# A change to a kernel

A Trainium2 kernel in Tile for eight cores. Each change is traced through the code before it is run; then its result is given, and at the end why.

## The inputs

From the reference program:

~~~python
kernel_name = 'mk_hybrid_d1_jaxref_r8_28cec6'
~~~

The reference program's inputs, by name, type and shape, before any split over the cores:

~~~text
L0_attn_a_x: bfloat16 [4, 512, 256]
L0_attn_a_w_y: bfloat16 [256, 256]
L0_attn_a_b_y: bfloat16 [256]
L0_attn_a_w_x: bfloat16 [256, 256]
L0_attn_a_b_x: bfloat16 [256]
L0_attn_a_conv_w: bfloat16 [4, 256]
L0_attn_a_conv_b: bfloat16 [256]
L0_attn_a_a_param: bfloat16 [256]
L0_attn_a_w_ig: bfloat16 [256, 256]
L0_attn_a_b_ig: bfloat16 [256]
L0_attn_a_w_ag: bfloat16 [256, 256]
L0_attn_a_b_ag: bfloat16 [256]
L0_attn_a_w_out: bfloat16 [256, 256]
L0_attn_a_b_out: bfloat16 [256]
L0_attn_b_wq: bfloat16 [256, 256]
L0_attn_b_wk: bfloat16 [256, 256]
L0_attn_b_wv: bfloat16 [256, 256]
L0_attn_b_tau: bfloat16 [1]
L0_attn_b_nu: bfloat16 [1]
L0_ffn_gate_w: bfloat16 [16, 256]
L0_ffn_w1: bfloat16 [16, 256, 176]
L0_ffn_w2: bfloat16 [16, 176, 256]
L0_ffn_sw1: bfloat16 [1, 256, 176]
L0_ffn_sw2: bfloat16 [1, 176, 256]
~~~

## The kernel

This version passes the check below. Parts that the changes do not touch are left out, as marked.

~~~python
from concourse import mybir, bass
from concourse.libnrt import (
    PhysicalAddress,
    get_dma_mask_from_physical,
    logical_to_physical_core_id,
    TRN2_NUM_CORES_PER_NODE as NODE,
)
from concourse.masks import make_identity
ACT = mybir.ActivationFunctionType
ALU = mybir.AluOpType
AX = mybir.AxisListType
F32 = mybir.dt.float32
BF = mybir.dt.bfloat16
ALL = [list(range(8))]
# ... lines 15 to 21 left out
    }
_PHYS = {}
def _phys(node_id):
    if node_id not in _PHYS:
        _PHYS[node_id] = [logical_to_physical_core_id(l, node_id, trn_type="TRN2") for l in range(NODE)]
    return _PHYS[node_id]
def arms(tc):
    for arm in tc.SwitchCoreId([mybir.EngineType.Pool], n=2 * NODE):
        phys = _phys(arm.node_id_4 & 1)
        l = phys.index(arm.pa.phys)
        first = l - l % 8
        yield l % 8, arm.pa.phys, phys[first:first + 8]
def mask_of(src, dst, n, taken=0):
    free = get_dma_mask_from_physical(src, dst) & ~taken
    es = [e for e in range(16) if free >> e & 1][:n]
    assert len(es) == n
    return sum(1 << e for e in es)
def transfer(out, in_, dst, mask, sem):
    pa = PhysicalAddress.from_phys(dst)
    return bass.RemoteDMATransfer(
        dma_engine_mask=mask,
        srcs=[in_],
        dsts=[bass.Dst(out, rid=pa.rid, pnc=pa.pnc, write_sem=sem)],
    )
def kernel(tc, ins, outs):
    nc = tc.nc
    A = lambda n: ins["L0_attn_a_" + n]
    B = lambda n: ins["L0_attn_b_" + n]
    Fn = lambda n: ins["L0_ffn_" + n]
    out = outs[0]
    V, S, G, T = nc.vector, nc.scalar, nc.gpsimd, nc.tensor
    import contextlib
# ... lines 54 to 62 stand in the diff
            return ps.tile([128, 1024], F32, tag="big", name=name)
        def sm(name="sm"):
            return ps.tile([128, 512], F32, tag="sm", name=name)
# ... lines 66 to 72 stand in the diff
        wx = tl([128, 2, 256], BF, "wx")
        nc.scalar.dma_start(out=wx[:], in_=A("w_x")[:, :].rearrange("(p c) l -> p c l", c=2))
        vecs = tl([128, 4, 2], BF, "vecs")
        def ldvec(i, n):
            nc.sync.dma_start(out=vecs[:, i, :], in_=A(n)[:].rearrange("(p c) -> p c", c=2))
        ldvec(0, "a_param")
        cwb = tl([128, 4, 256], BF, "cwb")
        nc.scalar.dma_start(out=cwb[:], in_=A("conv_w")[:, :].partition_broadcast(128))
        wy = tl([128, 2, 256], BF, "wy")
        nc.sync.dma_start(out=wy[:], in_=A("w_y")[:, :].rearrange("(p c) l -> p c l", c=2))
        cw4 = tl([4, 256], BF, "cw4")
        bxb = tl([4, 256], BF, "bxb")
        brow = tl([5, 256], BF, "brow")
        nc.sync.dma_start(out=cw4[:], in_=A("conv_w")[:, :])
        nc.sync.dma_start(out=bxb[:], in_=A("b_x")[:].partition_broadcast(4))
        ldvec(3, "b_y")
        wig = tl([128, 2, 256], BF, "wig")
        wag = tl([128, 2, 256], BF, "wag")
        nc.sync.dma_start(out=wag[:], in_=A("w_ag")[:, :].rearrange("(p c) l -> p c l", c=2))
        nc.sync.dma_start(out=brow[4:5, :], in_=A("conv_b")[:].partition_broadcast(1))
# ... lines 93 to 98 stand in the diff
        nc.sync.dma_start(out=wo[:], in_=A("w_out")[:, :].rearrange("(p c) l -> p c l", c=2))
        bo = tl([1, 256], BF, "bo")
        nc.sync.dma_start(out=bo[:], in_=A("b_out")[:].partition_broadcast(1))
        wqkv = tl([128, 3, 256], BF, "wqkv")
        for i, n in enumerate(["wq", "wk"]):
            for j in range(2):
                nc.sync.dma_start(out=wqkv[64 * j:64 * j + 64, i, :], in_=B(n)[:, :].rearrange("(g i r) d -> i g r d", g=2, i=2)[j])
        nc.sync.dma_start(out=wqkv[:, 2, :], in_=B("wv")[:, :])
        w1 = tl([128, 17, 2, 176], BF, "w1")
        w1d = Fn("w1")
# ... lines 109 to 117 stand in the diff
        nc.sync.dma_start(out=w2[0:48, 23, :], in_=Fn("sw2")[0, 128:176, :])
        for g in range(4):
            for q in range(4):
# ... lines 121 to 128 stand in the diff
        hsrc = tl([128, 2], F32, "hsrc")
        V.memset(hsrc[:, 0:1], 1.0)
        V.memset(hsrc[:, 1:2], 0.0)
        epst = tl([128, 1], F32, "epst")
        V.memset(epst[:], EPS)
        one23 = tl([128, 1], F32, "one23")
        V.memset(one23[:], 1.0 + 2.0 ** -23)
        lnh = tl([128, 1], F32, "lnh")
        V.memset(lnh[:], float(-0.6931471805599453))
        tiny = tl([128, 1], F32, "tiny")
        V.memset(tiny[:], 2.0 ** -63)
        e8 = tl([128, 1], F32, "e8")
        V.memset(e8[:], 1e-8)
        z256 = tl([128, 256], F32, "z256")
        V.memset(z256[:], 0.0)
        hsnd = tl([128, 2, 2], F32, "hsnd")
        V.memset(hsnd[:, 1], 0.0)
        hal = tl([128, 2, 2, 3], BF, "hal")
        V.memset(hal[:, 1], 0.0)
        gs8 = tl([128, 2, 8], F32, "gs8")
        V.memset(gs8[:, :, 4:8], -9.0)
# ... lines 150 to 156 stand in the diff
        warm(11)
        hm = tl([128, 1], F32, "hm")
        with tc.collective(replica_groups=ALL, shared_outs=[hm[:]], sems=1, alternate_barrier_sems=True) as cc:
            for r, me, chip in arms(tc):
                cc.remote_dma_fused([transfer(hm[:], hsrc[:, r % 2:r % 2 + 1], chip[r ^ 1], mask_of(me, chip[r ^ 1], 4), cc.sems[0].sem)])
            mrow = tl([5, 256], BF, "mrow")
            G.memset(mrow[:], 1.0)
            G.affine_select(out=mrow[:, 0:3], in_=mrow[:, 0:3], pattern=[[1, 3]], compare_op=ALU.is_ge, fill=0.0, base=-3, channel_multiplier=1)
            ones = tl([1, 128], BF, "ones")
            G.memset(ones[:], 1.0)
            cc.wait_inc(cc.sems[0], 4, acquire=[hm[:]])
        row = lambda x, b: x[b] if isinstance(x, list) else x[:, b, :]
        def stats2(xin, st, mv):
            for b in range(2):
                V.bn_stats(out=st[:, b, :], in_=row(xin, b))
            for b in range(2):
                V.bn_aggr(out=mv[:, b, :], in_=st[:, b, :])
        def stats(xin, b, st, mv):
            V.bn_stats(out=st[:, b, :], in_=xin[:, b, :])
            V.bn_aggr(out=mv[:, b, :], in_=st[:, b, :])
        def rstd(mv, rs, sl):
            S.activation(out=rs[:, sl], in_=mv[:, sl, 1], func=ACT.Ln, bias=epst[:])
            S.activation(out=rs[:, sl], in_=rs[:, sl], func=ACT.Exp, scale=-0.5)
        def center(xin, xn, mv, rs, b):
            V.tensor_scalar(out=xn[:, b, :], in0=row(xin, b), scalar1=mv[:, b, 0:1], scalar2=rs[:, b:b + 1], op0=ALU.subtract, op1=ALU.mult)
        def lnt():
            return (wk_.tile([128, 2, 6], F32, name="st"), wk_.tile([128, 2, 2], F32, name="mv"),
                    wk_.tile([128, 2], F32, name="rs"), wk_.tile([128, 2, 256], BF, name="xn"))
        def transpose_b(xn, pt, b):
            for c in range(2):
                T.transpose(out=pt[:, c * 256 + b * 128:c * 256 + (b + 1) * 128], in_=V_(xn[:, b, :])[:, c], identity=ident[:])
        ptv = lambda pt: pt[:, 0:512].rearrange("p (c b t) -> p c b t", c=2, b=2)
        st, mv, rs, xn = lnt()
        stats2(x0, st, mv)
        ap_ = vecs[:, 0, :]
        spa = tl([128, 2], F32, "spa")
        rstd(mv, rs, slice(0, 2))
        S.activation(out=spa[:], in_=ap_, func=ACT.Abs)
# ... lines 195 to 219 stand in the diff
        G.affine_select(out=tri[:], in_=tri[:], pattern=[[1, 128]], compare_op=ALU.is_ge, fill=0.0, base=0, channel_multiplier=-1)
        qkv = tl([128, 4, 24, 32], BF, "qkv")
# ... lines 222 to 227 stand in the diff
        def pack(copy, g):
            for c in range(2):
# ... lines 230 to 242 stand in the diff
        V.tensor_scalar(out=hb[:], in0=vecs[:, 1:3, :], scalar1=0.5, scalar2=None, op0=ALU.mult)
# ... lines 244 to 280 stand in the diff
        nx = tl([128, 2, 256], F32, "nx")
        hh = tl([128, 2, 256], F32, "hh")
        ca = tl([128, 2, 256], F32, "ca")
# ... lines 284 to 306 stand in the diff
        h0 = tl([128, 2], F32, "h0")
        with tc.collective(replica_groups=ALL, shared_outs=[h0[:]], sems=1, alternate_barrier_sems=True) as cc:
            for r, me, chip in arms(tc):
                cc.remote_dma_fused([transfer(h0[:], hsnd[:, r % 2], chip[r ^ 1], mask_of(me, chip[r ^ 1], 4), cc.sems[0].sem)])
# ... lines 311 to 326 stand in the diff
        warm(19)
        S.copy(out=gwT[:], in_=pg[:, 0:32].rearrange("p (c e) -> p c e", c=2))
        for c in range(2):
            S.copy(out=w1p[:, c, 20:22, :].rearrange("p k (q r) -> p (k q) r", r=16), in_=w1[:, 0:16, c, 160:176])
        pack(S.copy, 2)
# ... lines 332 to 337 stand in the diff
            T.matmul(out=o, lhsT=ones[:], rhs=bo[:], start=True, stop=False)
            T.matmul(out=o, lhsT=ident[:], rhs=x0[:, b, :], start=False, stop=False)
            for c in range(2):
                T.matmul(out=o, lhsT=hy[:, c, b * 128:(b + 1) * 128], rhs=wo[:, c, :], start=False, stop=False)
        for b in range(2):
            for c in range(2):
                T.matmul(out=po[b][:, 0:256], lhsT=cy[:, c, b * 128:(b + 1) * 128], rhs=wo2[:, c, :], start=False, stop=c == 1)
        warm(14, cy[:, 0, :], False)
# ... lines 346 to 360 stand in the diff
            if ch < 22:
                return w1p[:, c, ch, :]
# ... lines 363 to 379 stand in the diff
                    T.matmul(out=pg[:, b * 16:(b + 1) * 16], lhsT=xt[:, c, b * 128:(b + 1) * 128], rhs=gwT[:, c, :], start=c == 0, stop=c == 1)
            s = wk_.tile([128, 2, 16], F32, name="s")
            S.activation(out=s[:], in_=pg[:, 0:32].rearrange("p (b e) -> p b e", b=2), func=ACT.Tanh, scale=0.5)
            idle()
            def up(q):
                pw = big("pw1")
                for j in range(4):
                    ch = ORD[q * 4 + j]
                    n = 48 if ch == 23 else 128
                    for c in range(2):
                        T.matmul(out=pw[0:n, j * 256:(j + 1) * 256], lhsT=w1chunk(ch, c), rhs=xt[:, c, :], start=c == 0, stop=c == 1)
                if q > 0:
                    S.activation(out=hid[:, q * 4:q * 4 + 4, :], in_=pw[:].rearrange("p (j t) -> p j t", j=4), func=ACT.Silu)
                else:
                    S.activation(out=hid[0:48, 0, :], in_=pw[0:48, 0:256], func=ACT.Silu)
                    S.activation(out=hid[:, 1:4, :], in_=pw[:, 256:1024].rearrange("p (j t) -> p j t", j=3), func=ACT.Silu)
            sv = s[:].rearrange("p b (g i j) -> p (b g) i j", i=2, j=2)
            mx = wk_.tile([128, 8, 2], F32, name="mx")
            sp = wk_.tile([128, 8, 2], F32, name="sp")
            t1 = wk_.tile([128, 8], F32, name="t1")
            t2 = wk_.tile([128, 8], F32, name="t2")
            tp = wk_.tile([128, 2, 16], F32, name="tp")
            g8 = wk_.tile([128, 2, 8], F32, name="g8")
            m8 = wk_.tile([128, 2, 8], F32, name="m8")
            dn = wk_.tile([128, 2], F32, name="dn")
            cbm = wk_.tile([128, 2, 16], F32, name="cbm")
            V.tensor_tensor(out=mx[:], in0=sv[:, :, :, 0], in1=sv[:, :, :, 1], op=ALU.max)
            V.tensor_tensor(out=sp[:], in0=sv[:, :, :, 0], in1=sv[:, :, :, 1], op=ALU.add)
            V.tensor_scalar(out=tp[:], in0=s[:], scalar1=1.0, scalar2=None, op0=ALU.add)
            V.tensor_tensor(out=t1[:], in0=mx[:, :, 0], in1=mx[:, :, 1], op=ALU.add)
            V.tensor_tensor(out=t2[:], in0=sp[:, :, 0], in1=sp[:, :, 1], op=ALU.max)
            V.tensor_tensor(out=gs8[:, :, 0:4], in0=t1[:].rearrange("p (b g) -> p b g", b=2), in1=t2[:].rearrange("p (b g) -> p b g", b=2), op=ALU.max)
            for b in range(2):
                V.max(out=g8[:, b, :], in_=gs8[:, b, :])
            for b in range(2):
                V.scalar_tensor_tensor(out=tp[:, b, :].rearrange("p (g i) -> p g i", g=4), in0=gs8[:, b, 0:4].unsqueeze(2).to_broadcast([128, 4, 4]), scalar=g8[:, b, 1:2],
                                       in1=tp[:, b, :].rearrange("p (g i) -> p g i", g=4), op0=ALU.is_ge, op1=ALU.mult)
            for b in range(2):
                V.max(out=m8[:, b, :], in_=tp[:, b, :])
            V.scalar_tensor_tensor(out=dn[:], in0=m8[:, :, 0], scalar=2e-20, in1=m8[:, :, 1], op0=ALU.add, op1=ALU.add)
            for b in range(2):
                V.scalar_tensor_tensor(out=cbm[:, b, :], in0=tp[:, b, :], scalar=m8[:, b, 1:2], in1=tp[:, b, :], op0=ALU.is_ge, op1=ALU.mult)
            V.reciprocal(out=dn[:], in_=dn[:])
            dnb = lambda n: dn[:].unsqueeze(2).unsqueeze(3).to_broadcast([128, 2, 4, n])
            V.tensor_tensor(out=cbx[:, :, :, 0:4], in0=cbm[:].rearrange("p b (i q) -> p b q i", q=4), in1=dnb(4), op=ALU.mult)
            for i in range(2):
                V.tensor_tensor(out=cbx[:, :, :, 4 + 2 * i:6 + 2 * i], in0=cbm[:, :, 8 * i:8 * i + 8].rearrange("p b (q t) -> p b q t", t=2), in1=dnb(2), op=ALU.mult)
            for q in range(4):
                up(q)
            pct = smb("pct")
            for b in range(2):
                T.transpose(out=pct[:, b * 128:(b + 1) * 128], in_=cbx[:, b].rearrange("p q s -> p (q s)"), identity=ident[:])
            ct = wk_.tile([128, 256], BF, name="ct")
            V.tensor_copy(out=ct[:], in_=pct[:, 0:256])
            ac = accs("ac")
            def down(ks, b):
                for k in ks:
                    ch = ORD[k]
                    n = 48 if ch == 23 else 128
                    T.matmul(out=ac[b][:, 0:256], lhsT=hid[0:n, k, b * 128:(b + 1) * 128], rhs=w2[0:n, ch, :], start=k == 0, stop=k == 23)
            def weigh(lo, hi, n):
                for k in range(lo, hi):
                    V.stream_shuffle(out=cbt[:, k, :].bitcast(F32), in_=ct[:].bitcast(F32), mask=MASKS[k])
                w = cbt[:, lo:hi, :] if n == hi - lo else cbt[:, lo:hi, :].to_broadcast([128, n, 256])
                h = hid[:, 2 + 5 * lo:2 + 5 * lo + n, :]
                V.tensor_tensor(out=h, in0=h, in1=w, op=ALU.mult)
            up(4)
            down([0, 1], 0)
            down([0, 1], 1)
            up(5)
            S.preload_act_table_set("natural_log_exp_and_others")
            for g in range(4):
                weigh(g, g + 1, 5)
            weigh(4, 6, 2)
            for g in range(2):
                for b in range(2):
                    down(range(2 + 5 * g, 7 + 5 * g), b)
# ... lines 457 to 463 stand in the diff
            V.tensor_tensor(out=x2[:, b, :], in0=p, in1=x1[:, b, :], op=ALU.add)
            stats(x2, b, l2[0], l2[1])
            rstd(l2[1], l2[2], slice(b, b + 1))
            center(x2, l2[3], l2[1], l2[2], b)
# ... lines 468 to 477 stand in the diff
            x_ = tl([128, 2, 2, 128], BF, "xa%d" % b)
            xa.append(x_)
            with tc.collective(replica_groups=ALL, shared_outs=[x_[:]], sems=1, alternate_barrier_sems=True) as cc:
                for r, me, chip in arms(tc):
                    m1 = mask_of(me, chip[r ^ 1], 8)
                    m2 = mask_of(me, me, 8, m1)
# ... lines 484 to 489 stand in the diff
        for b in range(2):
            pq = big("pq")
            for hf in range(2):
                for c in range(2):
                    T.matmul(out=pq[:, hf * 512:hf * 512 + 256], lhsT=xa[b][:, hf, c, :], rhs=wT[:, c, 0:256], start=c == 0, stop=c == 1)
            pqs.append(pq[:].rearrange("p (t x) -> p t x", t=2)[:, :, 0:256])
            sss.append(wk_.tile([128, 2, 16], F32, name="ss"))
        for b in range(2):
            for hf in range(2):
                for c in range(2):
                    T.matmul(out=pvr[:, (2 * hf + b) * 128:(2 * hf + b) * 128 + 128], lhsT=xa[b][:, hf, c, :], rhs=wT[:, c, 256:384], start=c == 0, stop=c == 1)
        def invnorm(ss, vec=False):
            S.activation(out=ss, in_=ss, func=ACT.Ln, bias=tiny[:])
            S.activation(out=ss, in_=ss, func=ACT.Exp, scale=0.5)
            if vec:
                V.tensor_scalar(out=ss, in0=ss, scalar1=1e-8, scalar2=None, op0=ALU.add)
                V.reciprocal(out=ss, in_=ss)
            else:
                S.activation(out=ss, in_=ss, func=ACT.Ln, bias=e8[:])
                S.activation(out=ss, in_=ss, func=ACT.Exp, scale=-1.0)
        def square(b):
# ... lines 511 to 538 stand in the diff
            V.tensor_tensor(out=qkv[:, :, 16:24, 0:16], in0=pvr[:, 0:512].rearrange("p (t h d) -> p t h d", t=4, d=16), in1=vss[:].rearrange("p (t h) -> p t h", t=4).unsqueeze(3).to_broadcast([128, 4, 8, 16]), op=ALU.mult)
        ms = tl([128, 512], F32, "ms")
        mx = tl([128, 4, 8], F32, "mx")
        with tc.If(wv > 0):
            for tb in range(4):
                n = (tb + 1) * 128
                for sl in range(8):
                    g, j = sl // 4, sl % 4
                    pm = sm("pm")
                    T.matmul(out=pm[:, 0:n], lhsT=qkT[32 * j:32 * j + 32, g, tb * 128:n], rhs=qkT[32 * j:32 * j + 32, 2 + g, 0:n], start=True, stop=True)
# ... lines 549 to 555 stand in the diff
                pt = smb("ptm")
# ... lines 557 to 562 stand in the diff
        rec = tl([128, 4, 8], F32, "rec")
        atr = [tl([128, 2, 2, 64], BF, "atr%d" % g) for g in range(2)]
        x3 = tl([128, 2, 256], F32, "x3")
# ... lines 566 to 590 stand in the diff
                        T.matmul(out=pv[qb // 2][:, (qb % 2) * 256 + hd * 32:(qb % 2) * 256 + hd * 32 + 17], lhsT=pT[:, sl, o:o + 128], rhs=qkv[:, kb, 16 + hd, 0:17], start=kb == 0, stop=kb == qb)
        l3 = lnt()
        def send(g):
            pvv = [pv[i][:].rearrange("p (q h d) -> p q h d", q=2, d=32)[:, :, 4 * g:4 * g + 4] for i in range(2)]
            rr = [rec[:, 2 * i:2 * i + 2, 4 * g:4 * g + 4] for i in range(2)]
            for i in range(2):
                V.reciprocal(out=rr[i], in_=pvv[i][:, :, :, 16])
            for i in range(2):
                V.tensor_tensor(out=att[:, g, 2 * i:2 * i + 2].rearrange("p q (h d) -> p q h d", d=16), in0=pvv[i][:, :, :, 0:16], in1=rr[i].unsqueeze(3).to_broadcast([128, 2, 4, 16]), op=ALU.mult)
            with tc.collective(replica_groups=ALL, shared_outs=[atr[g][:]], sems=1, alternate_barrier_sems=True) as cc:
                for r, me, chip in arms(tc):
                    p = r % 2
                    m1 = mask_of(me, chip[r ^ 1], 8)
                    m2 = mask_of(me, me, 8, m1)
                    cc.remote_dma_fused([transfer(atr[g][:, p], att[:, g, 2 * (1 - p):2 * (1 - p) + 2], chip[r ^ 1], m1, cc.sems[0].sem),
                                         transfer(atr[g][:, p], att[:, g, 2 * p:2 * p + 2], me, m2, cc.sems[0].sem)])
                cc.wait_inc(cc.sems[0], 16, acquire=[atr[g][:]])
# ... lines 608 to 613 stand in the diff
        probs(1)
        pvmm(0)
        probs(2)
        pvmm(1)
        send(0)
        probs(3)
        pvmm(2)
        add3(0, 0)
# ... lines 622 to 643 stand in the diff
~~~

## The check

Each version is built for the chip and then run in the instruction-level simulator with its race detector on. The run must end, and the outputs must be finite and agree with the reference within bounds. A version can fail by a data race, a semaphore race, a deadlock, NaN or inf, wrong values, a read of memory that it has not written, or a refusal by the build. The simulator fills memory that was never written with NaN and refuses most reads of bytes that still belong to an earlier tile. Tile gives a tile its slot at its first write; tiles of one tag take their slots in the order in which the code first writes them, while other ready work may be reordered; a deadlock over slots is found when the kernel is built.

## Change 1, to the kernel above

~~~diff
--- before.py
+++ after.py
@@ -54,9 +54,12 @@
     with contextlib.ExitStack() as es:
         cst = es.enter_context(tc.sbuf_pool(name="cst", bufs=1))
         wk_ = es.enter_context(tc.sbuf_pool(name="wrk", bufs=2))
-        ps = es.enter_context(tc.psum_pool(name="ps", bufs=2))
         ET = mybir.EngineType
         es.enter_context(tc.manual_schedule(engines={ET.Activation, ET.DVE, ET.PE, ET.Pool}))
+        es1 = es.enter_context(contextlib.ExitStack())
+        ps1 = es1.enter_context(tc.psum_pool(name="ps1", bufs=1))
+        def one(k, name, dt=F32):
+            return ps1.tile([128, 512 if dt == F32 else 1024], dt, tag="b%d" % k, name=name)
         def tl(shape, dt, name):
             return cst.tile(shape, dt, name=name)
         def big(name="big"):
@@ -66,7 +69,7 @@
         def smb(name="smb"):
             return ps.tile([128, 1024], BF, tag="sm", name=name)
         def accs(name="acc"):
-            return [ps.tile([128, 512], F32, tag="acc%d" % b, name=name + str(b), bufs=1) for b in range(2)]
+            return [psa.tile([128, 512], F32, tag="acc%d" % b, name=name + str(b)) for b in range(2)]
         V_ = lambda ap: ap.rearrange("p (q c) -> p c q", c=2)
         x0 = tl([128, 2, 256], BF, "x0")
         nc.sync.dma_start(out=x0[:], in_=A("x")[0].rearrange("(b p) d -> p b d", p=128))
@@ -93,6 +96,9 @@
         ldvec(1, "b_ag")
         ldvec(2, "b_ig")
         nc.sync.dma_start(out=wig[:], in_=A("w_ig")[:, :].rearrange("(p c) l -> p c l", c=2))
+        tn = tl([128, 2], BF, "tn")
+        nc.sync.dma_start(out=tn[:, 0:1], in_=B("tau")[:].partition_broadcast(128))
+        nc.sync.dma_start(out=tn[:, 1:2], in_=B("nu")[:].partition_broadcast(128))
         gw = tl([16, 256], BF, "gw")
         nc.sync.dma_start(out=gw[:], in_=Fn("gate_w")[:, :])
         wo = tl([128, 2, 256], BF, "wo")
@@ -109,9 +115,6 @@
         for q in range(2):
             nc.sync.dma_start(out=w1[:, 8 * q:8 * q + 8], in_=w1d[8 * q:8 * q + 8].rearrange("e (p c) h -> p e c h", c=2))
         nc.sync.dma_start(out=w1[:, 16], in_=Fn("sw1")[0].rearrange("(p c) h -> p c h", c=2))
-        tn = tl([128, 2], BF, "tn")
-        nc.sync.dma_start(out=tn[:, 0:1], in_=B("tau")[:].partition_broadcast(128))
-        nc.sync.dma_start(out=tn[:, 1:2], in_=B("nu")[:].partition_broadcast(128))
         w2 = tl([128, 24, 256], BF, "w2")
         w2d = Fn("w2")
         nc.sync.dma_start(out=w2[:, 22, :], in_=Fn("sw2")[0, 0:128, :])
@@ -121,8 +124,9 @@
                 nc.sync.dma_start(out=w2[32 * q:32 * q + 32, 5 * g:5 * g + 5, :], in_=w2d[4 * g + q, 0:160, :].rearrange("(c r) d -> r c d", r=32))
         for q in range(8):
             nc.sync.dma_start(out=w2[16 * q:16 * q + 16, 20:22, :], in_=w2d[:, 160:176, :].rearrange("(i q) p d -> q p i d", q=8)[q])
-        fin = tl([128, 8, 2, 256], BF, "fin")
-        nc.sync.dma_start(out=fin[:].rearrange("p r b d -> p r (b d)"), in_=A("x")[0].rearrange("(p b) d -> p (b d)", p=128).unsqueeze(1).to_broadcast([128, 8, 512]))
+        fin = [tl([128, 8, 256], BF, "fin%d" % b) for b in range(2)]
+        for b in range(2):
+            nc.sync.dma_start(out=fin[b][:], in_=A("x")[0].rearrange("(p b) d -> p b d", p=128)[:, b].unsqueeze(1).to_broadcast([128, 8, 256]))
         S.preload_act_table_set("natural_log_exp_and_others")
         wrm = tl([128, 512], BF, "wrm")
         V.memset(wrm[:], 0.0)
@@ -150,7 +154,7 @@
         ident = tl([128, 128], BF, "ident")
         make_identity(nc, ident[:])
         def warm(n, rhs=None, early=True):
-            wps = accs("wps")[0] if early else sm("wps")
+            wps = one(1, "wps") if early else sm("wps")
             for _ in range(n):
                 r = wrm[:] if rhs is None else rhs
                 T.matmul(out=wps[:, 0:r.shape[1]], lhsT=wrm[:, 0:128], rhs=r, start=True, stop=True)
@@ -195,25 +199,23 @@
         S.activation(out=spa[:], in_=spa[:], func=ACT.Exp, scale=-1.0)
         S.activation(out=spa[:], in_=spa[:], func=ACT.Ln, bias=1.0)
         S.preload_act_table_set("gelu_and_others")
-        wk = tl([128, 2, 4, 256], BF, "wk")
+        wk = [tl([128, 2, 256], BF, "wk%d" % k) for k in range(4)]
         def wkk(k):
-            V.tensor_tensor(out=wk[:, :, k, :], in0=wx[:], in1=cwb[:, k:k + 1, :].to_broadcast([128, 2, 256]), op=ALU.mult)
-        xT = tl([128, 2, 260], BF, "xT")
+            V.tensor_tensor(out=wk[k][:], in0=wx[:], in1=cwb[:, k:k + 1, :].to_broadcast([128, 2, 256]), op=ALU.mult)
+        xT = [tl([128, 260], BF, "xT%d" % c) for c in range(2)]
         center(x0, xn, mv, rs, 1)
         center(x0, xn, mv, rs, 0)
-        pt = smb("pt")
+        pt = one(0, "pt", BF)
         transpose_b(xn, pt, 1)
         transpose_b(xn, pt, 0)
         wkk(3)
         V.tensor_copy(out=hal[:, 0], in_=ptv(pt)[:, :, 1, 125:128])
         hin = tl([128, 2, 3], BF, "hin")
-        h5 = tl([128, 1], F32, "h5")
         with tc.collective(replica_groups=ALL, shared_outs=[hin[:]], sems=1, alternate_barrier_sems=True) as cc:
             for r, me, chip in arms(tc):
                 cc.remote_dma_fused([transfer(hin[:], hal[:, r % 2], chip[r ^ 1], mask_of(me, chip[r ^ 1], 4), cc.sems[0].sem)])
             G.tensor_tensor(out=brow[0:4, :], in0=cw4[:], in1=bxb[:], op=ALU.mult)
             G.tensor_scalar(out=mrow[:, 0:3], in0=mrow[:, 0:3], scalar1=hm[0:5, 0:1], scalar2=None, op0=ALU.max)
-            G.tensor_scalar(out=h5[:], in0=hm[:], scalar1=-0.5, scalar2=0.5, op0=ALU.mult, op1=ALU.add)
             cc.wait_inc(cc.sems[0], 4, acquire=[hin[:]])
         tri = tl([128, 128], BF, "tri")
         G.memset(tri[:], 1.0)
@@ -222,6 +224,7 @@
         G.memset(qkv[:, :, :, 16:32], 0.0)
         G.memset(qkv[:, :, 8:16, 16:18], 1.0)
         G.memset(qkv[:, :, 16:24, 16], 1.0)
+        SGN = lambda: G.tensor_scalar(out=qkv[:, :, 0:8, 16], in0=qkv[:, :, 8:16, 16], scalar1=sgn[:, 0:1], scalar2=None, op0=ALU.mult)
         cbx = tl([128, 2, 4, 32], BF, "cbx")
         G.memset(cbx[:], 0.0)
         w1p = tl([128, 2, 22, 128], BF, "w1p")
@@ -230,13 +233,29 @@
                 copy(out=w1p[:, c, 5 * g:5 * g + 5, :].rearrange("p k (q r) -> p k q r", r=32), in_=w1[:, 4 * g:4 * g + 4, c, 0:160].rearrange("p q (k r) -> p k q r", r=32))
         pack(G.tensor_copy, 0)
         pack(G.tensor_copy, 1)
-        V.tensor_copy(out=xT[:, :, 131:259], in_=ptv(pt)[:, :, 1])
-        V.tensor_copy(out=xT[:, :, 3:131], in_=ptv(pt)[:, :, 0])
-        for k in (2, 1, 0):
-            wkk(k)
+        py = [one(4 + m, "py%d" % m) for m in range(2)]
+        pc = [one(2 + m, "pc%d" % m) for m in range(2)]
+        def tap(m, k):
+            for c in range(2):
+                T.matmul(out=pc[m][:, 0:256], lhsT=V_(wk[k][:, c, :])[:, m], rhs=xT[c][:, k:k + 256], start=(k == 3 and c == 0), stop=False)
+        for c in range(2):
+            V.tensor_copy(out=xT[c][:, 3:259], in_=pt[:, c * 256:(c + 1) * 256])
+        warm(4, wk[3][:, 0, :])
+        for m in range(2):
+            tap(m, 3)
+        wkk(2)
         byf = tl([128, 2], F32, "byf")
         V.tensor_copy(out=byf[:], in_=vecs[:, 3, :])
-        V.tensor_copy(out=xT[:, :, 0:3], in_=hin[:])
+        yg = tl([128, 2, 256], BF, "yg")
+        for m in range(2):
+            for c in range(2):
+                T.matmul(out=py[m][:, 0:256], lhsT=V_(wy[:, c, :])[:, m], rhs=xT[c][:, 3:259], start=c == 0, stop=c == 1)
+            S.activation(out=yg[:, m, :], in_=py[m][:, 0:256], func=ACT.Gelu, bias=byf[:, m:m + 1])
+        S.preload_act_table_set("exp_and_others")
+        for c in range(2):
+            V.tensor_copy(out=xT[c][:, 0:3], in_=hin[:, c])
+        for k in (1, 0):
+            wkk(k)
         spm = tl([128, 2], F32, "spm")
         c2 = tl([128, 2], F32, "c2")
         hb = tl([128, 2, 2], F32, "hb")
@@ -244,37 +263,34 @@
         V.tensor_scalar(out=spm[:], in0=ap_, scalar1=0.0, scalar2=None, op0=ALU.max)
         V.tensor_tensor(out=c2[:], in0=spa[:], in1=spm[:], op=ALU.add)
         V.tensor_scalar(out=c2[:], in0=c2[:], scalar1=-4.0, scalar2=None, op0=ALU.mult)
-        warm(4, wk[:, 0, 3, :])
-        py = sm("py")
-        pc = big("pc")
-        pcm = [pc[:, 0:256], pc[:, 512:768]]
-        def tap(m, k):
-            for c in range(2):
-                T.matmul(out=pcm[m], lhsT=V_(wk[:, c, k, :])[:, m], rhs=xT[:, c, k:k + 256], start=(k == 3 and c == 0), stop=False)
-        for m in range(2):
-            tap(m, 3)
-        for m in range(2):
-            for c in range(2):
-                T.matmul(out=py[:, m * 256:(m + 1) * 256], lhsT=V_(wy[:, c, :])[:, m], rhs=xT[:, c, 3:259], start=c == 0, stop=c == 1)
+        cv = tl([128, 2, 256], BF, "cv")
         for m in range(2):
             for k in (2, 1, 0):
                 tap(m, k)
-            T.matmul(out=pcm[m], lhsT=V_(brow[:])[:, m], rhs=mrow[:], start=False, stop=True)
-        yg = tl([128, 2, 256], BF, "yg")
-        for m in range(2):
-            S.activation(out=yg[:, m, :], in_=py[:, m * 256:(m + 1) * 256], func=ACT.Gelu, bias=byf[:, m:m + 1])
-        S.preload_act_table_set("exp_and_others")
-        cv = tl([128, 2, 256], BF, "cv")
-        for m in range(2):
-            V.tensor_copy(out=cv[:, m], in_=pcm[m])
-        pa = big("pa")
+            T.matmul(out=pc[m][:, 0:256], lhsT=V_(brow[:])[:, m], rhs=mrow[:], start=False, stop=True)
+            if m == 0:
+                tnf = tl([128, 2], F32, "tnf")
+                ntau = tl([128, 1], F32, "ntau")
+                V.tensor_copy(out=tnf[:], in_=tn[:])
+                V.tensor_scalar(out=ntau[:], in0=tnf[:, 0:1], scalar1=-1.0, scalar2=None, op0=ALU.mult)
+                V.tensor_tensor(out=ntau[:], in0=ntau[:], in1=tnf[:, 0:1], op=ALU.min)
+                sgn = tl([128, 1], F32, "sgn")
+                V.tensor_scalar(out=sgn[:], in0=tnf[:, 0:1], scalar1=0.0, scalar2=None, op0=ALU.is_ge)
+                V.tensor_scalar(out=sgn[:], in0=sgn[:], scalar1=-2.0, scalar2=1.0, op0=ALU.mult, op1=ALU.add)
+                wide = tl([1, 1], mybir.dt.int32, "wide")
+                V.tensor_scalar(out=wide[:], in0=ntau[0:1, :], scalar1=-32.0, scalar2=None, op0=ALU.is_lt)
+            V.tensor_copy(out=cv[:, m], in_=pc[m][:, 0:256])
+        _, wv = nc.values_load_multi_w_load_instructions(wide[0:1, 0:1], min_val=0, max_val=1, skip_runtime_bounds_check_because="the DVE wrote a comparison")
+        wv = wv[0]
         th = tl([128, 2, 256], F32, "th")
         tx = tl([128, 2, 256], F32, "tx")
-        warm(3, wk[:, 0, 0, :])
-        for g, w in ((0, wag), (1, wig)):
-            for m in range(2):
-                for c in range(2):
-                    T.matmul(out=pa[:, g * 512 + m * 256:g * 512 + (m + 1) * 256], lhsT=V_(w[:, c, :])[:, m], rhs=cv[:, c, :], start=c == 0, stop=c == 1)
+        pa = [[one(0, "pa00"), one(4, "pa01")], [one(5, "pa10"), one(6, "pa11")]]
+        def gate(g, m):
+            w = (wag, wig)[g]
+            for c in range(2):
+                T.matmul(out=pa[g][m][:, 0:256], lhsT=V_(w[:, c, :])[:, m], rhs=cv[:, c, :], start=c == 0, stop=c == 1)
+        SGN()
+        warm(3, wk[0][:, 0, :])
         a = tl([128, 2, 256], F32, "a")
         a2 = tl([128, 2, 256], F32, "a2")
         mu = tl([128, 2, 256], F32, "mu")
@@ -284,23 +300,23 @@
         hy = tl([128, 2, 256], BF, "hy")
         cy = tl([128, 2, 256], BF, "cy")
         for m in range(2):
-            S.activation(out=th[:, m, :], in_=pa[:, m * 256:(m + 1) * 256], func=ACT.Tanh, bias=hb[:, 0, m:m + 1], scale=0.5)
+            gate(0, m)
+            S.activation(out=th[:, m, :], in_=pa[0][m][:, 0:256], func=ACT.Tanh, bias=hb[:, 0, m:m + 1], scale=0.5)
         for m in range(2):
             S.activation(out=a[:, m, :], in_=th[:, m, :], func=ACT.Exp, bias=c2[:, m:m + 1], scale=c2[:, m:m + 1])
-        for m in range(2):
-            S.activation(out=tx[:, m, :], in_=pa[:, 512 + m * 256:512 + (m + 1) * 256], func=ACT.Tanh, bias=hb[:, 1, m:m + 1], scale=0.5)
+            V.scalar_tensor_tensor(out=a2[:, m, 0:1], in0=a[:, m, 0:1], scalar=hm[:, 0:1], in1=a[:, m, 0:1], op0=ALU.mult, op1=ALU.mult)
+            V.tensor_tensor(out=a2[:, m, 1:256], in0=a[:, m, 1:256], in1=a[:, m, 1:256], op=ALU.mult)
+        for m in range(2):
+            gate(1, m)
+            S.activation(out=tx[:, m, :], in_=pa[1][m][:, 0:256], func=ACT.Tanh, bias=hb[:, 1, m:m + 1], scale=0.5)
+            V.scalar_tensor_tensor(out=nx[:, m], in0=tx[:, m], scalar=1.0, in1=cv[:, m], op0=ALU.add, op1=ALU.mult)
         S.preload_act_table_set("natural_log_exp_and_others")
         for m in range(2):
-            V.tensor_tensor(out=a2[:, m, :], in0=a[:, m, :], in1=a[:, m, :], op=ALU.mult)
+            V.tensor_tensor_scan(out=ca[:, m, :], data0=a[:, m, :], data1=z256[:], initial=1.0, op0=ALU.mult, op1=ALU.add)
+        V.tensor_tensor(out=cy[:], in0=ca[:], in1=yg[:], op=ALU.mult)
         for m in range(2):
             S.activation(out=mu[:, m], in_=a2[:, m], func=ACT.Ln, bias=one23[:], scale=-1.0)
             S.activation(out=mu[:, m], in_=mu[:, m], func=ACT.Exp, scale=0.5, bias=lnh[:])
-        for m in range(2):
-            V.scalar_tensor_tensor(out=nx[:, m], in0=tx[:, m], scalar=1.0, in1=cv[:, m], op0=ALU.add, op1=ALU.mult)
-        for m in range(2):
-            V.tensor_tensor_scan(out=ca[:, m, :], data0=a[:, m, :], data1=z256[:], initial=1.0, op0=ALU.mult, op1=ALU.add)
-        for m in range(2):
-            V.tensor_scalar(out=mu[:, m, 0:1], in0=mu[:, m, 0:1], scalar1=h5[:, 0:1], scalar2=None, op0=ALU.max)
             V.tensor_tensor(out=nx[:, m], in0=nx[:, m], in1=mu[:, m], op=ALU.mult)
             V.tensor_tensor_scan(out=hh[:, m, :], data0=a[:, m, :], data1=nx[:, m, :], initial=0.0, op0=ALU.mult, op1=ALU.add)
         V.tensor_copy(out=hsnd[:, 0], in_=hh[:, :, 255])
@@ -311,16 +327,15 @@
             cc.wait_inc(cc.sems[0], 4, acquire=[h0[:]])
         V.tensor_tensor(out=hy[:, 0], in0=hh[:, 0], in1=yg[:, 0], op=ALU.mult)
         V.tensor_tensor(out=hy[:, 1], in0=hh[:, 1], in1=yg[:, 1], op=ALU.mult)
-        V.tensor_tensor(out=cy[:], in0=ca[:], in1=yg[:], op=ALU.mult)
         wo2 = tl([128, 2, 256], BF, "wo2")
         for c in range(2):
             V.tensor_scalar(out=wo2[:, c, :], in0=wo[:, c, :], scalar1=h0[:, c:c + 1], scalar2=None, op0=ALU.mult)
         gwT = tl([128, 2, 16], BF, "gwT")
         wT = tl([128, 2, 384], BF, "wT")
-        pg = smb("pg")
+        pg = one(2, "pg", BF)
         for c in range(2):
             T.transpose(out=pg[:, c * 16:(c + 1) * 16], in_=V_(gw[:])[:, c], identity=ident[0:16, 0:16])
-        pw = smb("pw")
+        pw = one(7, "pw", BF)
         for i in range(3):
             for c in range(2):
                 T.transpose(out=pw[:, c * 384 + i * 128:c * 384 + (i + 1) * 128], in_=V_(wqkv[:, i, :])[:, c], identity=ident[:])
@@ -332,6 +347,10 @@
         pack(S.copy, 3)
         S.copy(out=wT[:], in_=pw[:, 0:768].rearrange("p (c e) -> p c e", c=2))
         x1 = tl([128, 2, 256], F32, "x1")
+        es1.close()
+        psa = es.enter_context(tc.psum_pool(name="psa", bufs=1))
+        es2 = es.enter_context(contextlib.ExitStack())
+        ps = es2.enter_context(tc.psum_pool(name="ps", bufs=2))
         po = accs("po")
         for b in range(2):
             o = po[b][:, 0:256]
@@ -346,15 +365,6 @@
         ln = lnt()
         pov = [po[b][:, 0:256] for b in range(2)]
         stats2(pov, ln[0], ln[1])
-        tnf = tl([128, 2], F32, "tnf")
-        ntau = tl([128, 1], F32, "ntau")
-        V.tensor_copy(out=tnf[:], in_=tn[:])
-        V.tensor_scalar(out=ntau[:], in0=tnf[:, 0:1], scalar1=-1.0, scalar2=None, op0=ALU.mult)
-        V.tensor_tensor(out=ntau[:], in0=ntau[:], in1=tnf[:, 0:1], op=ALU.min)
-        wide = tl([1, 1], mybir.dt.int32, "wide")
-        V.tensor_scalar(out=wide[:], in0=ntau[0:1, :], scalar1=-32.0, scalar2=None, op0=ALU.is_lt)
-        _, wv = nc.values_load_multi_w_load_instructions(wide[0:1, 0:1], min_val=0, max_val=1, skip_runtime_bounds_check_because="the DVE wrote a comparison")
-        wv = wv[0]
         MASKS = [[i] * 32 for i in range(4)] + [[4 + 2 * i] * 16 + [5 + 2 * i] * 16 for i in range(2)]
         ORD = [23, 22] + list(range(22))
         def w1chunk(ch, c):
@@ -363,17 +373,20 @@
             return w1[:, 16, c, 0:128] if ch == 22 else w1[:, 16, c, 128:176]
         cbt = tl([128, 6, 256], BF, "cbt")
         hid = tl([128, 24, 256], BF, "hid")
-        def moe(xin, ln, emit, idle=lambda: None):
+        def moe(xin, ln, emit, idle=lambda: None, post=lambda b: None, lull=(0, 0)):
             st, mv, rs, xn = ln
             rstd(mv, rs, slice(0, 2))
             S.preload_act_table_set("silu_and_others")
             center(xin, xn, mv, rs, 0)
             center(xin, xn, mv, rs, 1)
-            pt = smb("pt")
-            transpose_b(xn, pt, 0)
-            transpose_b(xn, pt, 1)
             xt = wk_.tile([128, 2, 256], BF, name="xt")
-            V.tensor_copy(out=xt[:], in_=pt[:, 0:512].rearrange("p (c t) -> p c t", c=2))
+            for b in range(2):
+                pt = smb("pt")
+                transpose_b(xn, pt, b)
+                if b == 0:
+                    warm(lull[0], xn[:, 0, :], False)
+                V.tensor_copy(out=xt[:, :, b * 128:(b + 1) * 128], in_=ptv(pt)[:, :, b])
+            warm(lull[1], xn[:, 0, :], False)
             pg = sm("pgate")
             for b in range(2):
                 for c in range(2):
@@ -457,7 +470,9 @@
             down(range(12, 24), 0)
             emit(0, ac[0][:, 0:256])
             down(range(12, 24), 1)
+            post(0)
             emit(1, ac[1][:, 0:256])
+            post(1)
         x2 = tl([128, 2, 256], F32, "x2")
         l2 = lnt()
         def emit1(b, p):
@@ -468,10 +483,9 @@
         def keep():
             for b in range(2):
                 S.copy(out=x1[:, b, :], in_=pov[b])
-        moe(pov, ln, emit1, keep)
-        pt = smb("pt3")
         xa = []
-        for b in range(2):
+        def post1(b):
+            pt = smb("pt3")
             transpose_b(l2[3], pt, b)
             xt3 = tl([128, 2, 128], BF, "xt3%d" % b)
             S.copy(out=xt3[:], in_=ptv(pt)[:, :, b])
@@ -484,6 +498,7 @@
                     cc.remote_dma_fused([transfer(x_[:, r % 2], xt3[:], chip[r ^ 1], m1, cc.sems[0].sem),
                                          transfer(x_[:, r % 2], xt3[:], me, m2, cc.sems[0].sem)])
                 cc.wait_inc(cc.sems[0], 16, acquire=[x_[:]])
+        moe(pov, ln, emit1, keep, post1)
         qkT = tl([128, 4, 512], BF, "qkT")
         pqs, sss = [], []
         pvr = accs("pvr")[0]
@@ -511,28 +526,24 @@
             sq = wk_.tile([128, 2, 256], F32, name="sq")
             S.activation(out=sq[:], in_=pqs[b], func=ACT.Square)
             V.tensor_reduce(out=sss[b][:].rearrange("p t h -> p (t h)"), in_=sq[:].rearrange("p t (h d) -> p (t h) d", d=16), axis=AX.X, op=ALU.add)
-            invnorm(sss[b][:])
         def scale_qk(b):
-            V.tensor_scalar(out=sss[b][:, :, 0:8], in0=sss[b][:, :, 0:8], scalar1=tnf[:, 0:1], scalar2=None, op0=ALU.mult)
             V.tensor_tensor(out=qkv[:, b:4:2, 0:16, 0:16], in0=pqs[b].rearrange("p t (h d) -> p t h d", d=16), in1=sss[b][:].unsqueeze(3).to_broadcast([128, 2, 16, 16]), op=ALU.mult)
         def flip(tb, eng):
             pt = smb("ptq")
             for g in range(4):
                 T.transpose(out=pt[:, g * 128:(g + 1) * 128], in_=qkv[:, tb, g * 4:(g + 1) * 4, :].rearrange("p h d -> p (h d)"), identity=ident[:])
-            eng(out=qkT[:, :, tb * 128:(tb + 1) * 128], in_=pt[:, 0:512].rearrange("p (g t) -> p g t", g=4))
+            V.tensor_scalar(out=qkT[:, 0:2, tb * 128:(tb + 1) * 128], in0=pt[:, 0:256].rearrange("p (g t) -> p g t", g=2), scalar1=tnf[:, 0:1], scalar2=None, op0=ALU.mult)
+            eng(out=qkT[:, 2:4, tb * 128:(tb + 1) * 128], in_=pt[:, 256:512].rearrange("p (g t) -> p g t", g=2))
         square(0)
+        square(1)
+        invnorm(sss[0][:])
         scale_qk(0)
-        square(1)
+        invnorm(sss[1][:])
         flip(0, V.tensor_copy)
         flip(2, V.tensor_copy)
         scale_qk(1)
         flip(1, S.copy)
-        flip(3, V.tensor_copy)
-        vsq = tl([128, 32, 16], F32, "vsq")
-        vss = tl([128, 32], F32, "vss")
-        vr = pvr[:, 0:512].rearrange("p (h d) -> p h d", d=16)
-        S.activation(out=vsq[:], in_=vr, func=ACT.Square)
-        V.tensor_reduce(out=vss[:], in_=vsq[:], axis=AX.X, op=ALU.add)
+        flip(3, S.copy)
         def scale_v():
             invnorm(vss[:], True)
             V.tensor_scalar(out=vss[:], in0=vss[:], scalar1=tnf[:, 1:2], scalar2=None, op0=ALU.mult)
@@ -549,7 +560,8 @@
                     V.tensor_copy(out=ms[:, 0:n], in_=pm[:, 0:n])
                     G.affine_select(out=ms[:, n - 128:n], in_=ms[:, n - 128:n], pattern=[[-1, 128]], compare_op=ALU.is_ge, fill=-3e38, base=0, channel_multiplier=1)
                     V.tensor_reduce(out=mx[:, tb, sl:sl + 1], in_=ms[:, 0:n], axis=AX.X, op=ALU.max)
-            V.tensor_scalar(out=mx[:], in0=mx[:], scalar1=-1.0, scalar2=ntau[:, 0:1], op0=ALU.mult, op1=ALU.subtract)
+            V.tensor_scalar(out=mx[:], in0=mx[:], scalar1=-1.0, scalar2=ntau[:, 0:1], op0=ALU.mult, op1=ALU.add)
+            V.tensor_scalar(out=qkv[:, :, 0:8, 0:16], in0=qkv[:, :, 0:8, 0:16], scalar1=tnf[:, 0:1], scalar2=None, op0=ALU.mult)
             V.tensor_copy(out=qkv[:, :, 0:8, 16], in_=mx[:])
             V.tensor_tensor(out=qkv[:, :, 0:8, 17], in0=mx[:], in1=qkv[:, :, 0:8, 16], op=ALU.subtract)
             for tb in range(4):
@@ -557,6 +569,11 @@
                 for g in range(2):
                     T.transpose(out=pt[:, g * 128:(g + 1) * 128], in_=qkv[:, tb, g * 4:(g + 1) * 4, :].rearrange("p h d -> p (h d)"), identity=ident[:])
                 V.tensor_copy(out=qkT[:, 0:2, tb * 128:(tb + 1) * 128], in_=pt[:, 0:256].rearrange("p (g t) -> p g t", g=2))
+        vsq = tl([128, 32, 16], F32, "vsq")
+        vss = tl([128, 32], F32, "vss")
+        vr = pvr[:, 0:512].rearrange("p (h d) -> p h d", d=16)
+        S.activation(out=vsq[:], in_=vr, func=ACT.Square)
+        V.tensor_reduce(out=vss[:], in_=vsq[:], axis=AX.X, op=ALU.add)
         OFF = [0, 512, 1024, 896]
         pT = tl([128, 8, 1280], BF, "pT")
         att = tl([128, 2, 4, 64], BF, "att")
@@ -566,25 +583,32 @@
         def scores(hd, kb, o):
             g, j = hd // 4, hd % 4
             T.matmul(out=o, lhsT=qkT[32 * j:32 * j + 32, 2 + g, kb * 128:(kb + 1) * 128], rhs=qkT[32 * j:32 * j + 32, g, kb * 128:512], start=True, stop=True)
-        def probs(j):
-            p3 = sm("p3")
-            for i in range(2):
-                hd = j + 4 * i
-                p1 = big("p1")
-                scores(hd, 0, p1[:, 0:512])
-                scores(hd, 1, p1[:, 512:896])
-                scores(hd, 3, p1[:, 896:1024])
-                scores(hd, 2, p3[:, i * 256:(i + 1) * 256])
-                S.activation(out=pT[:, hd, 0:1024], in_=p1[:], func=ACT.Exp, bias=ntau[:])
-            S.activation(out=pT[:, j:j + 5:4, 1024:1280], in_=p3[:].rearrange("p (i t) -> p i t", i=2), func=ACT.Exp, bias=ntau[:])
-            for i in range(2):
-                hd = j + 4 * i
-                for o in (0, 512, 896):
-                    V.tensor_tensor(out=pT[:, hd, o:o + 128], in0=pT[:, hd, o:o + 128], in1=tri[:], op=ALU.mult)
-            V.tensor_tensor(out=pT[:, j:j + 5:4, 1024:1152], in0=pT[:, j:j + 5:4, 1024:1152], in1=tri[:].unsqueeze(1).to_broadcast([128, 2, 128]), op=ALU.mult)
-        def pvmm(j):
-            for i in range(2):
-                sl, hd = j + 4 * i, 4 * (j // 2) + 2 * i + j % 2
+        def probs(s):
+            sl = 4 * (s % 2) + 2 * (s // 2)
+            A, B_ = sl, sl + 1
+            pA0, pB0 = bk(), bk()
+            scores(A, 0, pA0)
+            scores(B_, 0, pB0)
+            for hd, p in ((A, pA0), (B_, pB0)):
+                S.activation(out=pT[:, hd, 0:512], in_=p, func=ACT.Exp)
+                V.tensor_tensor(out=pT[:, hd, 0:128], in0=pT[:, hd, 0:128], in1=tri[:], op=ALU.mult)
+            pA1, pB1 = bk(), bk()
+            scores(A, 1, pA1[:, 0:384])
+            scores(B_, 1, pB1[:, 0:384])
+            p2 = bk()
+            scores(A, 2, p2[:, 0:256])
+            scores(B_, 3, pB1[:, 384:512])
+            scores(A, 3, pA1[:, 384:512])
+            scores(B_, 2, p2[:, 256:512])
+            for hd, p in ((A, pA1), (B_, pB1)):
+                S.activation(out=pT[:, hd, 512:1024], in_=p, func=ACT.Exp)
+                V.tensor_tensor(out=pT[:, hd, 512:640], in0=pT[:, hd, 512:640], in1=tri[:], op=ALU.mult)
+                V.tensor_tensor(out=pT[:, hd, 896:1024], in0=pT[:, hd, 896:1024], in1=tri[:], op=ALU.mult)
+            S.activation(out=pT[:, sl:sl + 2, 1024:1280], in_=p2.rearrange("p (i t) -> p i t", i=2), func=ACT.Exp)
+            V.tensor_tensor(out=pT[:, sl:sl + 2, 1024:1152], in0=pT[:, sl:sl + 2, 1024:1152], in1=tri[:].unsqueeze(1).to_broadcast([128, 2, 128]), op=ALU.mult)
+        def pvmm(s):
+            for t in range(2):
+                sl, hd = 4 * (s % 2) + 2 * (s // 2) + t, 4 * (s // 2) + 2 * (s % 2) + t
                 for qb in range(4):
                     for kb in range(qb + 1):
                         o = OFF[kb] + (qb - kb) * 128
@@ -608,6 +632,10 @@
         def add3(g, b):
             V.tensor_tensor(out=x3[:, b, :].rearrange("p (s c) -> p s c", s=2)[:, :, 64 * g:64 * g + 64], in0=x2[:, b, :].rearrange("p (s c) -> p s c", s=2)[:, :, 64 * g:64 * g + 64],
                             in1=atr[g][:, :, b, :], op=ALU.add)
+        es2.close()
+        es3 = es.enter_context(contextlib.ExitStack())
+        ps3 = es3.enter_context(tc.psum_pool(name="ps3", bufs=6))
+        bk = lambda: ps3.tile([128, 512], F32, tag="sb", name="sb")[:]
         probs(0)
         scale_v()
         pv = accs("pv")
@@ -622,22 +650,22 @@
         add3(0, 1)
         pvmm(3)
         send(1)
-        warm(12, att[:, 1].rearrange("p q c -> p (q c)"), False)
+        es3.close()
+        ps = es.enter_context(tc.psum_pool(name="ps4", bufs=2))
+        warm(15, att[:, 1].rearrange("p q c -> p (q c)"), False)
         for b in range(2):
             add3(1, b)
         stats2(x3, l3[0], l3[1])
         yo = [tl([128, 256], BF, "yo%d" % b) for b in range(2)]
         def emit2(b, p):
             V.tensor_tensor(out=yo[b][:], in0=p, in1=x3[:, b, :], op=ALU.add)
-        moe(x3, l3, emit2)
-        with tc.collective(replica_groups=ALL, shared_outs=[fin[:]], sems=2, alternate_barrier_sems=True) as cc:
-            for b in range(2):
+        moe(x3, l3, emit2, lull=(0, 3))
+        ov = out[:, :, :].rearrange("b t d -> (b t) d").rearrange("(r k p) d -> p r k d", p=128, k=2)
+        for b in range(2):
+            with tc.collective(replica_groups=ALL, shared_outs=[fin[b][:]], sems=1, alternate_barrier_sems=True) as cc:
                 for r, me, chip in arms(tc):
-                    cc.remote_dma_fused([transfer(fin[:, r, b], yo[b][:], chip[0], mask_of(me, chip[0], 16 if r < 4 else 8), cc.sems[b].sem)])
-            for b in range(2):
+                    cc.remote_dma_fused([transfer(fin[b][:, r], yo[b][:], chip[0], mask_of(me, chip[0], 16 if r < 4 else 8), cc.sems[0].sem)])
                 for r, me, chip in arms(tc):
                     if r == 0:
-                        cc.wait_inc(cc.sems[b], 96, acquire=[fin[:, :, b]])
-        ov = out[:, :, :].rearrange("b t d -> (b t) d").rearrange("(r k p) d -> p r k d", p=128, k=2)
-        for b in range(2):
-            nc.sync.dma_start(out=ov[:, :, b], in_=fin[:, :, b])
+                        cc.wait_inc(cc.sems[0], 96, acquire=[fin[b][:]])
+            nc.sync.dma_start(out=ov[:, :, b], in_=fin[b][:])
~~~

### Trace

1. The hunks in order.
 - Pools: `ps` goes; `ps1` has tags b0..b7, bufs=1. `accs` uses `psa`.
 - `tn` DMAs move earlier. `fin` splits per `b`. `warm` uses `one(1)` when early.
 - `wk`, `xT` split by tap and chunk; `h5` removed; `SGN` added on Pool.
 - Conv, gates and recurrence reordered: banks b0, b2..b6; `tnf`, `ntau`, `wide`, `wv` move up, `sgn` is new.
 - `a2[:, m, 0:1]` takes `hm`; the `mu` max goes. `pg`, `pw` take b2, b7.
 - `es1` closes; `psa` and `ps` open. `moe` gets `post` and `lull`; `xa` sends move into `post1`.
 - Attention: tau applied in `flip`, bias in column 16, `probs`/`pvmm` renumbered, pool `ps3` with six banks, then `ps4`.
 - The final collective becomes two.

2. PSUM space. Each `one` tile is 512 fp32 or 1024 bf16, 2048 bytes, one bank; eight tags fill eight banks. After `es1.close()`: `psa` 2, `ps` big 2×2 = 4, sm 2, total 8. After `es2.close()`: 2 + 6 = 8. `ps4` again 4 + 2. The sums fit exactly.

3. Does a closed pool leave a live reader? `pg` and `pw` are last read by `S.copy(out=gwT[:]...)` and `S.copy(out=wT[:]...)`, both before `es1.close()`. `pqs` and `ptq` are read in `scale_qk` and `flip`, before `es2.close()`. `pvr` is an `accs` tile in `psa`, so `scale_v()` after that close still has it, and `pv = accs("pv")` follows. The names `ps`, `psa`, `bk` are bound before the first call that uses them; every early `warm` call uses `ps1`.

4. Slot cycles in `ps1`? b0: `pt`, last read by the two `xT` copies, then `pa00`. b4: `py0`, read by Gelu, then `pa01`; b5: `py1`, then `pa10`. b2: `pc0`, read by the `cv` copy, then `pg`. Each reader precedes the next writer in code and waits on nothing behind that writer. PE: taps k=3, both `py`, then taps 2, 1, 0, which need `wkk(1)`, `wkk(0)`; DVE does these after the `hin` copy, which needs only `hal` and Pool's wait. No cycle.

5. Conv data. `xT[c][:, 3:259]` takes `pt[:, c*256:(c+1)*256]`, both 128-token halves in order; `hin[:, c]` fills 0:3. Tap k=0 reads 0:256, k=3 reads 3:259; column 259 is never read. Each `pc[m]` has a bank of its own, so `start` at k=3, c=0 cannot clear the other chain's bits, a loss that the Trainium skill's PSUM page says raises no error.

6. Without `h5`, is token 0 still right? Even r sends 1.0 to its odd neighbour, odd sends 0. For `hm`=0, a2[0]=0, and `mu` = 0.5·sqrt(1+2^-23), the old 0.5. For `hm`=1, a2 = a·a, where the old max with 0 did nothing. `hm` is acquired by the first collective. Columns 1:256 come from the second instruction, so all of `a2` is written before Ln.

7. `SGN`. `sgn` is 1 − 2·(tau≥0), −1 for tau ≥ 0. Pool writes it to q column 16 after its own memsets, SBUF operands only. `flip` multiplies q by tau: column 16 becomes −|tau|, exact in bf16; k column 16 is 1. The score is tau·q·k − |tau|, so Exp without `bias=ntau` matches. Columns 17:32 of q are zero.

8. The `If` branch. `pm` now holds M−|tau| at the maximum; `-mx + ntau` = −M+|tau|−|tau| = −M. The q values are scaled by tau before the second transpose, whose copy does not scale. Consistent; `ntau` and `wide` are written before `values_load`, which waits on DVE work whose only data input is the `tn` DMA.

9. Do DVE and ScalarE read one bank of `ptq` together in `flip(1, S.copy)`? Both read the same tile; Tile orders two engines on a bank of one tensor. Closed.

10. Renumbering. New s=0: slots 0,1 → hd 0,1; s=1: 4,5 → 2,3; s=2: 2,3 → 4,5; s=3: 6,7 → 6,7. The old map gives the same pairs. `send(0)` needs hd 0..3, done by `pvmm(0)` and `pvmm(1)`. Offsets 0, 512, 896, 1024 match `OFF`, and each gets its `tri`. One `probs` call uses five of six slots.

11. Row tiles. Slots A and B sit at partitions 32j and 32(j+1), hence different row tiles; `p2` receives both: `scores(A, 2, p2[:, 0:256])`, then B3, A3, then `scores(B_, 2, p2[:, 256:512])`. The PSUM page warns that two row tiles in one bank collide. Can A2 and B2 overlap? A3 uses A2's rows and so streams behind it; B2 stands behind A3, and the Trainium skill's TensorE page states that matmuls start and end in program order. B2 therefore starts after A2's columns have gone in. The margin is thin but ordered. `pA0`, `pA1` see only A, `pB0`, `pB1` only B.

12. `moe`. Per b, `transpose_b` writes columns c·256+b·128 and `ptv(pt)[:, :, b]` reads just those. `warm(0, ...)` makes a tile that is never written; a slot is given at first write, so none is taken. With `lull=(0, 3)` the three matmuls follow the second copy and their slot frees when the first copy is done.

13. `post1(0)` runs after `emit1(0)` has centred `l2[3]` row 0; its transpose stands after `down(range(12, 24), 1)` on PE. ScalarE's `xt3` copy precedes `emit1(1)`'s rstd and waits only on earlier work. Pool's wait for 16 (8+8 engines) needs the neighbour's same send. `xa` is filled before `pq` reads it.

14. Final sends. Per b, 4×16 + 4×8 = 96, as waited. `fin[b]` has its own init DMA and its own collective. Could sends for b=1 fill the count for b=0? Each collective has its own barrier, alternating, with all eight cores signalling ready, the form of the consecutive `xa` collectives; core 0 waits 96 inside the first. The allocation of semaphores is not printed, a remaining uncertainty.

15. Weighing: no step ends in a fault. The riskiest access is B2 into `p2`, closed by the A3 matmul placed between; next, the two final collectives. The forecast is a pass.

Verdict before the run: it passes the check (chance of passing: 75 in 100).

### Result

The version failed with a data race.

~~~text
concourse.bass_interp.WorkerRaceCondition: Worker process crashed during simulation: 1 (exit code 1), 2 (exit code 1), 3 (exit code 1), 4 (exit code 1), 5 (exit code 1), 6 (exit code 1), 7 (exit code 1), 8 (exit code 1)
Worker 1 raised bass_rust.PsumBankConflict: PSUM bank conflict (core 0): PE WRITE(sb_2344) and the earlier PE WRITE(sb_2344) both use PSUM bank 4, partitions 0-31, and nothing orders them: the earlier instruction is PE instruction #504 and engine PE is only synchronized with PE instructions through #494. PSUM collision: two Tensor Engine matmuls from different row tiles (stationary operands at SBUF partitions 0 and 32, tiling mode 32x128) write the same PSUM bank quadrant (partitions 0-127 and 0-127) without ordering. The PE array runs different row tiles of one tiling mode concurrently; on tr [cut]
Prior Instruction I-2345 :  PE Matmult out=[dt.float32@sb_2344_set:[[512, 128], [1, 256]]] in=[dt.bfloat16@qkT_2000_set+256:[[2048, 32], [1, 256]], dt.bfloat16@qkT_2000_set+1280:[[2048, 32], [1, 128]]] start_tensor_calc=True stop_tensor_calc=True tile_size=(32, 128) tile_position=(0, 0) ldweights=False  layer=timed_kernel
Current Instruction I-2348 :  PE Matmult out=[dt.float32@sb_2344_set+256:[[512, 128], [1, 256]]] in=[dt.bfloat16@qkT_2000_set+65792:[[2048, 32], [1, 256]], dt.bfloat16@qkT_2000_set+66816:[[2048, 32], [1, 128]]] start_tensor_calc=True stop_tensor_calc=True tile_size=(32, 128) tile_position=(32, 0) ldweights=False  update:S[PE_88]++1 layer=timed_kernel
Prior Instruction Traceback:
File "kernel.py", line 639, in kernel
probs(0)
File "kernel.py", line 599, in probs
scores(A, 2, p2[:, 0:256])
File "kernel.py", line 585, in scores
T.matmul(out=o, lhsT=qkT[32 * j:32 * j + 32, 2 + g, kb * 128:(kb + 1) * 128], rhs=qkT[32 * j:32 * j + 32, g, kb * 
~~~

## Trying a fix

The message sets two PE writes against each other in bank 4, tile `sb_2344`. The earlier, I-2345, PE #504, is `scores(A, 2, p2[:, 0:256])` at tile position (0, 0). The current one, I-2348, writes columns 256 on from position (32, 0), so it is `scores(B_, 2, p2[:, 256:512])`; the cut hides its traceback. PE is synchronized only through #494. Step 11 of the trace saw this sharing but took A3 between them as an order. Queue order is not enough: the Trainium skill's PSUM page says that row tiles of one mode must not write one bank unsynchronized. The old `p3` paired `j` and `j + 4`, one row tile; change 1 pairs `sl` and `sl + 1`. Each head needs its own bank for block 2. `pA0`, `pB0`, `pA1`, `pB1` each hold one head, and `pm` is per slot.

~~~diff
--- before.py
+++ after.py
@@ -596,14 +596,15 @@
             scores(A, 1, pA1[:, 0:384])
             scores(B_, 1, pB1[:, 0:384])
-            p2 = bk()
-            scores(A, 2, p2[:, 0:256])
+            pA2, pB2 = bk(), bk()
+            scores(A, 2, pA2[:, 0:256])
             scores(B_, 3, pB1[:, 384:512])
             scores(A, 3, pA1[:, 384:512])
-            scores(B_, 2, p2[:, 256:512])
+            scores(B_, 2, pB2[:, 0:256])
             for hd, p in ((A, pA1), (B_, pB1)):
                 S.activation(out=pT[:, hd, 512:1024], in_=p, func=ACT.Exp)
                 V.tensor_tensor(out=pT[:, hd, 512:640], in0=pT[:, hd, 512:640], in1=tri[:], op=ALU.mult)
                 V.tensor_tensor(out=pT[:, hd, 896:1024], in0=pT[:, hd, 896:1024], in1=tri[:], op=ALU.mult)
-            S.activation(out=pT[:, sl:sl + 2, 1024:1280], in_=p2.rearrange("p (i t) -> p i t", i=2), func=ACT.Exp)
+            for hd, p in ((A, pA2), (B_, pB2)):
+                S.activation(out=pT[:, hd, 1024:1280], in_=p[:, 0:256], func=ACT.Exp)
             V.tensor_tensor(out=pT[:, sl:sl + 2, 1024:1152], in0=pT[:, sl:sl + 2, 1024:1152], in1=tri[:].unsqueeze(1).to_broadcast([128, 2, 128]), op=ALU.mult)
         def pvmm(s):
~~~

Every score bank now belongs to one head, hence to one row tile. A call of `probs` takes six tiles, exactly the `bufs=6` of `ps3`; with two banks of `psa` the total stays eight. The next call's first write waits for the Exp of the slot's former tile, and that Exp waited for its matmuls, so reuse is ordered without a cycle. The values are unchanged. What remains is a fault further on, in the sends, the second `moe` or the two final collectives. Chance of passing: 81 in 100.

The patched version passed the check.

The run confirms that a bank of its own for each head's block 2 closes the conflict and that nothing behind it fails; the patched version was not run on a chip. It cures the fault: no two row tiles write one score tile, and a slot's next tile waits for the Exp that read the former one. It gives up the joint Exp of block 2, now two per call, and the spare slot: each call fills all six tiles of `ps3`, two of them half used. The regrouped heads and the rest of the change stay.

## Why change 1 failed

The deciding rule, in the message and on the PSUM page: different row tiles of one tiling mode run concurrently and must not write the same bank quadrant unordered. Before the change `hd = j + 4 * i` filled `p3`, so `hd % 4`, and with it the row tile, was the same for both writers.

The PSUM page reports error 1004 on chip for such writes at four or more columns; the failure shown here, with B3 and A3 between, comes from the simulator.

The trace in hindsight. Step 11 found the exact pair and then closed it: "B2 therefore starts after A2's columns have gone in." It took program-order start and end as separation in time. The TensorE page gives no such separation: matmuls of different row groups start about 4 ns apart and overlap, and completing in order does not mean that one has finished before the next begins. That A3 streams behind A2 does not give it either, because A2 can still drain into PSUM while later matmuls run. `hd % 4` with `B_ = sl + 1` showed the two row tiles, and no wait stands between them.

Step 15 called this the riskiest access and let the interposed A3 settle it. Its other doubt, the two final collectives, did not come true: the patched version passed with them untouched.

Steps 4, 13 and 14 also err, without bearing on this failure, where they speak of "Pool's wait" and of core 0 waiting for 96 inside the first collective. As written here, `cc.wait_inc` only declares the count that a semaphore will gain and itself holds no engine; this core's later accesses to the buffers in `acquire=`, such as the `hin` copies, the `pq` matmuls and the output DMA of `fin[b]`, wait for it.

To carry over. When a change regroups small-K matmuls into shared PSUM banks, compute each writer's row tile from its operand's start partition; if two of one tiling mode differ in one bank and quadrant, look for a wait or an explicit drain between them, since PE program order and matmuls placed between do not count.
